# A change to a kernel

A Trainium2 kernel in raw Bass. Each change is traced through the code before it is run; then its result is given, and at the end why.

## The inputs

From the reference program:

~~~python
kernel_name = 'mk_gnn_preln_d1_gnn_r8_7c8c53'
_drawn_inputs = setup_inputs
def setup_inputs(seed: int=0):
    np.random.seed(seed)
    _w = jnp.asarray
    def _rec_inputs():
        import jax
        import jax.numpy as jnp
        _gk = jax.random.key(seed)
        x = -0.0005121 + 1.001 * jax.random.normal(jax.random.fold_in(_gk, 1), (6250, 64), jnp.float32)
        src = jax.random.randint(jax.random.fold_in(_gk, 2), (200000,), 0, 6250, jnp.int32)
        dst = jnp.minimum((6250 * jax.random.uniform(jax.random.fold_in(_gk, 3), (200000,)) ** 2.0).astype(jnp.int32), 49999)
        _o = jnp.argsort(dst, stable=True)
        src = src[_o]
        dst = dst[_o]
        edge_attr_64 = 0.000189758 + 1.00013 * jax.random.normal(jax.random.fold_in(_gk, 12), (200000, 64), jnp.float32)
        return (x, src, dst, edge_attr_64)
    x, src, dst, edge_attr_64 = _rec_inputs()
    def _L0_gnn_setup():
        import jax, jax.numpy as jnp
        import numpy as np
        N_NODES = 6250
        N_EDGES = 100000
        D_NODE = 64
        HID = 64
        N_TGT = 64
        def _init_linear(key, fan_in, fan_out):
            kw, kb = jax.random.split(key)
            bound = 1.0 / np.sqrt(fan_in)
            W = jax.random.uniform(kw, (fan_in, fan_out), minval=-bound, maxval=bound, dtype=jnp.float32)
            b = jax.random.uniform(kb, (fan_out,), minval=-bound, maxval=bound, dtype=jnp.float32)
            return (W, b)
        key = jax.random.key(seed)
        ks = jax.random.split(key, 8)
        x = jax.random.normal(ks[0], (N_NODES, D_NODE), dtype=jnp.float32)
        edge_index = jax.random.randint(ks[1], (2, N_EDGES), 0, N_NODES, dtype=jnp.int64)
        edge_attr = jax.random.normal(ks[2], (N_EDGES, HID), dtype=jnp.float32)
        u = jax.random.normal(ks[3], (1, 16), dtype=jnp.float32)
        batch = jnp.zeros((N_NODES,), dtype=jnp.int64)
        W1a, b1a = _init_linear(ks[4], D_NODE + HID, HID)
        W1b, b1b = _init_linear(ks[5], HID, HID)
        W2a, b2a = _init_linear(ks[6], D_NODE + HID, HID)
        W2b, b2b = _init_linear(ks[7], HID, N_TGT)
        return {'x': x, 'edge_index': edge_index, 'edge_attr': edge_attr, 'u': u, 'batch': batch, 'W1a': W1a, 'b1a': b1a, 'W1b': W1b, 'b1b': b1b, 'W2a': W2a, 'b2a': b2a, 'W2b': W2b, 'b2b': b2b}
    _L0_gnn_all = _L0_gnn_setup()
    _L0_gnn_in = {k: v for k, v in _L0_gnn_all.items() if k in ('u', 'W1a', 'b1a', 'W1b', 'b1b', 'W2a', 'b2a', 'W2b', 'b2b')}
    del _L0_gnn_all
    return {'x': x, 'src': src, 'dst': dst, 'edge_attr_64': edge_attr_64, 'L0_gnn_u': _L0_gnn_in['u'], 'L0_gnn_W1a': _L0_gnn_in['W1a'], 'L0_gnn_b1a': _L0_gnn_in['b1a'], 'L0_gnn_W1b': _L0_gnn_in['W1b'], 'L0_gnn_b1b': _L0_gnn_in['b1b'], 'L0_gnn_W2a': _L0_gnn_in['W2a'], 'L0_gnn_b2a': _L0_gnn_in['b2a'], 'L0_gnn_W2b': _L0_gnn_in['W2b'], 'L0_gnn_b2b': _L0_gnn_in['b2b']}
def setup_inputs(seed=0):
    import zlib
    import numpy as np
    out = dict(_drawn_inputs(seed))
    spreads = {}
    factors = {'edge_attr_64': 8.0,
     'L0_gnn_W1a': 6.748,
     'L0_gnn_b1a': 8.0,
     'L0_gnn_W1b': 2.915,
     'L0_gnn_b1b': 5.064,
     'L0_gnn_b2a': 5.473}
    for name, (base, spread) in spreads.items():
        noise = np.random.default_rng([zlib.crc32(name.encode()), seed]).standard_normal(out[name].shape)
        drawn = base * np.exp(spread * noise) if base else spread * noise
        out[name] = jnp.asarray(drawn.astype(out[name].dtype))
    for name, factor in factors.items():
        out[name] = (out[name] * factor).astype(out[name].dtype)
    return out
~~~

## The kernel

This version passes the check below. Parts that the changes do not touch are left out, as marked.

~~~python
import concourse.bass as bass
from concourse import mybir
from contextlib import ExitStack
N_NODES, D, N_EDGES = 6250, 64, 200000
# ... lines 5 to 18 stand in the diff
NODES = NT * P
# ... lines 20 to 43 stand in the diff
        def pb(name, shape, dt=f32):
            return ctx.enter_context(nc.psum_tensor(name, shape, dt))
        def sem(name):
            return ctx.enter_context(nc.semaphore(name))
        p_table = nc.dram_tensor("p_table", [NODES, D], f32).ap()
        digits = nc.dram_tensor("digits", [4, EDGES], bf16).ap()
        bases = nc.dram_tensor("bases", [1, ALL], i32).ap()
        sums = [nc.dram_tensor(f"sums{k}", [NODES, W], f32).ap() for k in range(TABLES)]
        ident = sb("ident", [P, P])
        upto = sb("upto", [P, P])
        spread = sb("spread", [4, 2, P], bf16)
        wts = sb("wts", [P, WCOLS])
# ... lines 56 to 61 stand in the diff
        xc = sb("xc", [P, NT, D])
        stat = sb("stat", [P, 3, NT])
# ... lines 64 to 93 stand in the diff
        gidx = sb("gidx", [P, RING, TPG], i32)
        grow = sb("grow", [P, RING, TPG, D])
        same = sb("same", [P, 2, TPG, P])
        rank = sb("rank", [P, 2, TPG])
        pick = sb("pick", [P, 2, TPG])
        sidx = sb("sidx", [P, RING, TPG], i32)
        rr = sb("rr", [P, 2, TPG, W])
        vv = sb("vv", [P, RING, TPG, W])
        srcs_ps = [pb(f"srcs_ps{b}", [P, 512]) for b in range(2)]
        dsts_ps = [pb(f"dsts_ps{b}", [P, 512]) for b in range(2)]
        z_ps = [pb(f"z_ps{b}", [P, 512]) for b in range(2)]
        c_ps = [pb(f"c_ps{b}", [P, 512]) for b in range(2)]
        (x_in, w_in, src_in, dst_in, rows_in0, rows_in1, digits_out, bases_out, base_in, base_row_in, ptab_out,
# ... lines 107 to 117 stand in the diff
            sem(n) for n in ("h_ready", "ht_raw", "ht_ready", "ht_kept", "p_raw", "p_ready"))
        et_in, wp_in, dig_in, gathered = ([sem(f"{n}{s}") for s in range(RING)] for n in ("et_in", "wp_in", "dig_in", "gathered"))
        scattered = [sem(f"scattered{k}") for k in range(TABLES)]
        ids_ready, onehot_ready, same_ready, z_ready, zsum_ready, gidx_ready, relu_ready, comb_ready, rows_ready, groups_ended, rank_ready = (
            sem(n) for n in ("ids_ready", "onehot_ready", "same_ready", "z_ready", "zsum_ready", "gidx_ready", "relu_ready",
# ... lines 123 to 159 stand in the diff
                    for s in range(RING):
                        g = i * RING + s
                        sp.wait_ge(z_ready, done(g + 1))
                        load(s, g + RING)
                        sp.dma_start(et[0:D, s, :], e_t[:, bass.ds((g + RING) * GE, GE)]).then_inc(et_in[s], 16)
# ... lines 165 to 180 stand in the diff
                nc.gpsimd.memset(upto[:], 1.0).then_inc(consts_ready, 1)
                nc.gpsimd.iota(trash_i[:], pattern=[[0, 1]], base=TRASH, channel_multiplier=1).then_inc(consts_ready, 1)
                nc.gpsimd.iota(wlane_i[:], pattern=[[0, 1]], base=1 - D, channel_multiplier=1).then_inc(consts_ready, 1)
                nc.gpsimd.memset(spread[:], 0.0).then_inc(consts_ready, 1)
                pool.wait_ge(consts_ready, 5)
                nc.gpsimd.affine_select(out=ident[:], in_=ident[:], compare_op=ALU.not_equal, fill=1.0, base=0,
# ... lines 187 to 207 stand in the diff
                            out=grow[:, slot, k, :], out_offset=None, in_=p_table[:, :],
                            in_offset=bass.IndirectOffsetOnAxis(ap=gidx[:, slot, k:k + 1], axis=0),
# ... lines 210 to 220 stand in the diff
                            out_offset=bass.IndirectOffsetOnAxis(ap=sidx[:, slot, k:k + 1], axis=0),
# ... lines 222 to 296 stand in the diff
                    main(z_ready)
                with act.Else():
                    main(zsum_ready)
                def mlp(b, m):
                    act.wait_ge(at_raw, done(m + 1))
                    act.wait_ge(hid_raw, done(m - 1))
                    nc.scalar.activation(at_st[:, b, :], srcs_ps[b][0:W, :], ACT.Copy).then_inc(at_ready, 1)
                    act.wait_ge(hid_raw, done(m + 1))
                    act.wait_ge(res_raw, done(m - 1))
                    nc.scalar.activation(hid_st[0:D, b, :], z_ps[b][0:D, :], ACT.Relu).then_inc(hid_ready, 1)
                turns_of_two(act, mlp)
            @block.vector
            def _(dve):
                steps = [0]
                def step(ins):
# ... lines 312 to 324 stand in the diff
                mean = stat[:, 0, :].rearrange("p (t a) -> p t a", a=1).to_broadcast([P, NT, D])
                step(nc.vector.tensor_tensor(xc[:], xs[:], mean, ALU.subtract))
                step(nc.vector.tensor_tensor(sq, xc[:], xc[:], ALU.mult))
                nc.vector.tensor_reduce(stat[:, 1, :], sq, AX.X, ALU.add).then_inc(var_ready, 1)
                dve.wait_ge(std_ready, 1)
                step(nc.vector.reciprocal(stat[:, 0, :], stat[:, 2, :]))
                def norm(b, m):
# ... lines 332 to 363 stand in the diff
                step(nc.vector.tensor_scalar(basew[:], basew[:], 1.0, None, ALU.subtract))
                def compare(slot, g):
                    b = slot % 2
                    dve.wait_ge(ids_ready, done(g + 1))
                    dve.wait_ge(z_ready, done(g - RING + 1))
                    nc.vector.tensor_scalar(et[D:P, slot, :], dsts_ps[b][D:P, :], basew[D:P, bass.ds(g, 1)], None,
                                            ALU.is_equal).then_inc(onehot_ready, 1)
                    dve.wait_ge(comb_ready, done(g - 1))
                    for k in range(TPG):
                        ins = nc.vector.scalar_tensor_tensor(
# ... lines 374 to 376 left out
                    ins.then_inc(rank_ready, 1)
                    dve.wait_ge(rank_ready, (g * 2 + 1) + START)
                    nc.vector.scalar_tensor_tensor(out=pick[:, b, :], in0=rank[:, b, :], scalar=1.0,
                                                   in1=src_t[:, bass.ds(g * TPG, TPG)], op0=ALU.is_equal,
                                                   op1=ALU.mult).then_inc(rank_ready, 1)
                    dve.wait_ge(rank_ready, (g * 2 + 2) + START)
                    dve.wait_ge(groups_ended, done(g - RING + 1))
                    nc.vector.tensor_scalar(sidx[:, slot, :], pick[:, b, :], trash[:, 0:1], None, ALU.add).then_inc(same_ready, 1)
                def add(slot, turn, g):
                    b = slot % 2
# ... lines 387 to 417 stand in the diff
                    nc.vector.tensor_tensor(a_st[:, b, :, :], total[:, bass.ds(m * TPG, TPG), :], rcount, ALU.mult).then_inc(a_ready, 1)
                def result(b, m):
                    dve.wait_ge(res_raw, done(m + 1))
# ... lines 421 to 448 stand in the diff
                    t.then_inc(ht_raw, 1)
                def p_rows(b, m):
                    pe.wait_ge(ht_ready, done(m + 1))
                    pe.wait_ge(p_ready, done(m - 1))
                    for k in range(TPG):
# ... lines 454 to 475 stand in the diff
                    pe.wait_ge(same_ready, done(g - 1))
                    nc.tensor.matmul(dsts_ps[b][:], spread[:, 1, :], dig[:, slot, :], start=True, stop=True)
                    nc.tensor.matmul(srcs_ps[b][:], spread[:, 0, :], dig[:, slot, :], start=True, stop=True).then_inc(ids_ready, 1)
                def z(slot, turn, g):
                    b = slot % 2
                    pe.wait_ge(et_in[slot], (turn + 1) * 16)
                    pe.wait_ge(wp_in[slot], (turn + 1) * 16)
                    pe.wait_ge(relu_ready, done(g - 1))
                    pe.wait_ge(onehot_ready, done(g + 1))
                    for k in range(TPG):
                        t = nc.tensor.matmul(z_ps[b][:, k * D:(k + 1) * D], et[:, slot, k * P:(k + 1) * P], wp[:, slot, :],
                                             start=True, stop=True)
                    t.then_inc(z_ready, 1)
                def combine(slot, g):
                    b = slot % 2
                    pe.wait_ge(same_ready, done(g + 1))
                    pe.wait_ge(relu_ready, done(g + 1))
                    pe.wait_ge(rows_ready, done(g - 1))
                    for k in range(TPG):
                        t = nc.tensor.matmul(c_ps[b][:, k * W:(k + 1) * W], same[:, b, k, :], rr[:, b, k, :],
                                             start=True, stop=True)
# ... lines 497 to 512 stand in the diff
                    pe.sem_inc(pe_past, 1)
                    for k in range(TPG):
                        t = nc.tensor.transpose(srcs_ps[b][0:W, k * P:(k + 1) * P], a_st[:, b, k, :], ident[:])
                    t.then_inc(at_raw, 1)
                def mlp(b, m):
                    pe.wait_ge(at_ready, done(m + 1))
                    pe.wait_ge(hid_ready, done(m - 1))
                    nc.tensor.matmul(z_ps[b][0:D, :], wts[0:W, C_W2A_TOP:C_W2A_TOP + D], ht[:, bass.ds(m * GE, GE)],
                                     start=True, stop=False)
                    nc.tensor.matmul(z_ps[b][0:D, :], wc[:], at_st[:, b, :], start=False, stop=True).then_inc(hid_raw, 1)
                    pe.wait_ge(hid_ready, done(m + 1))
                    pe.wait_ge(res_ready, done(m - 1))
                    for k in range(TPG):
# ... lines 526 to 532 stand in the diff
    import concourse.bacc as bacc
    from concourse.bass_utils import run_bass_kernel_spmd
    more = EDGES - N_EDGES
    e_t = np.pad(np.asarray(edge_attr_64), ((0, more), (0, 0))).T
    src_p = np.pad(np.asarray(src), (0, more), constant_values=PAD_NODE)
# ... lines 538 to 550 stand in the diff
    nc = bacc.Bacc("TRN2", target_bir_lowering=False, num_devices=1)
    args = [nc.dram_tensor(n, a.shape, mybir.dt.from_np(a.dtype), kind="ExternalInput").ap() for n, a in arrays.items()]
# ... lines 553 to 556 left out
~~~

## The check

Each version is built for the chip and then run in the instruction-level simulator with its race detector on. The run must end, and the outputs must be finite and agree with the reference within bounds. A version can fail by a data race, a semaphore race, a deadlock, NaN or inf, wrong values, a read of memory that it has not written, or a refusal by the build. The simulator fills memory that was never written with NaN and refuses most reads of bytes that still belong to an earlier tile.

## Change 1, to the kernel above

~~~diff
--- before.py
+++ after.py
@@ -5,14 +5,15 @@
 P = 128
 TPG = 4
 GE = P * TPG
-RING = 4
-TURNS = -(-N_EDGES // (GE * RING))
-GROUPS = TURNS * RING
-EXTRA = 8
-ALL = GROUPS + EXTRA
+RING = 6
+GROUPS = -(-N_EDGES // GE)
+TURNS = GROUPS // RING
+LEFT = GROUPS % RING
+ROWG = 4
+ROWP = -(-(GROUPS + RING) // ROWG)
+ALL = ROWP * ROWG
 EDGES = ALL * GE
 COLS = EDGES // P
-ROWP = ALL // RING
 NT = -(-N_NODES // P)
 NT += -NT % TPG
 NTURNS = NT // TPG
@@ -20,24 +21,25 @@
 W = D + 1
 PAD_NODE = N_NODES
 TRASH = N_NODES + 1
-REUSE = 1
-TABLES = TPG * REUSE
+TABLES = 6
+LAG = -(-TABLES // TPG)
 WIN = P - D
 START = RING + 1
 EPS = 1e-5
 C_W1A_TOP = 0
 C_W1A_BOT = C_W1A_TOP + D
-C_W1B_T = C_W1A_BOT + RING * D
+C_W1B_T = C_W1A_BOT + D
 C_W2A_TOP = C_W1B_T + W
 C_W2A_BOT = C_W2A_TOP + D
 C_W2B = C_W2A_BOT + D
 WCOLS = C_W2B + D
+CHUNKS = [(0, 1)] + [(m, m + 4) for m in range(1, NTURNS, 4)]
 def done(n):
     return n + START
 def gnn_kernel(nc, x, e_t, src_col, dst_col, src_row, dst_row, weights, out):
     f32, i32, bf16 = mybir.dt.float32, mybir.dt.int32, mybir.dt.bfloat16
     ALU, ACT, AX = mybir.AluOpType, mybir.ActivationFunctionType, mybir.AxisListType
-    assert TRASH + P <= NODES
+    assert TRASH + P <= NODES and RING * TPG % TABLES == 0 and RING % 2 == 0 and NTURNS % 4 == 1
     with ExitStack() as ctx:
         def sb(name, shape, dt=f32):
             return ctx.enter_context(nc.sbuf_tensor(name, shape, dt))
@@ -56,6 +58,7 @@
         wc = sb("wc", [W, D])
         trash_i = sb("trash_i", [P, 1], i32)
         trash = sb("trash", [P, 1])
+        untrash = sb("untrash", [P, 1])
         epsb = sb("epsb", [P, 1])
         ones = sb("ones", [ROWP, P])
         xs = sb("xs", [P, NT, D])
@@ -64,30 +67,27 @@
         h_st = sb("h_st", [P, 2, TPG, D])
         ht_st = sb("ht_st", [W, 2, GE])
         ht = sb("ht", [W, NODES])
-        tab = [sb(f"tab{k}", [P, NT * W]) for k in range(4)]
+        tab = [sb(f"tab{k}", [P, NT * W]) for k in range(TABLES)]
         a_st = sb("a_st", [P, 2, TPG, W])
         at_st = sb("at_st", [W, 2, GE])
-        hid_st = sb("hid_st", [W, 2, GE])
-        sq = tab[1][:, 0:NT * D].rearrange("p (t d) -> p t d", d=D)
+        hid_st = ht_st
+        sq = tab[5][:, 0:NT * D].rearrange("p (t d) -> p t d", d=D)
         srcf = sb("srcf", [P, COLS])
         src_t = sb("src_t", [P, COLS])
-        dsti = sb("dsti", [P, COLS], i32)
+        dsti = tab[5][:, 0:COLS].bitcast(i32)
         basew = sb("basew", [P, ALL])
         base_i = sb("base_i", [P, ALL], i32)
         wlane_i = sb("wlane_i", [P, 1], i32)
         wlane = sb("wlane", [P, 1])
-        glow = sb("glow", [ROWP, 2, RING])
-        glow_i = sb("glow_i", [ROWP, RING], i32)
-        wide = sb("wide", [ROWP, RING])
+        glow = sb("glow", [ROWP, 2, ROWG])
+        glow_i = sb("glow_i", [ROWP, ROWG], i32)
+        wide = sb("wide", [ROWP, ROWG])
         wides = sb("wides", [ROWP, 1])
         fits = sb("fits", [P, 1])
         fits_i = sb("fits_i", [P, 1], i32)
         ids_i = src_t[:].bitcast(i32)
-        row_i = [sb(f"row_i{r}", [ROWP, RING * GE], i32) for r in range(2)]
-        dig_i = tab[3][0:ROWP, 0:RING * GE].bitcast(i32)
-        dig_j = tab[2][0:ROWP, 0:RING * GE].bitcast(i32)
-        dig_b = sb("dig_b", [ROWP, 4, RING * GE], bf16)
-        dstf = tab[1][0:ROWP, 0:RING * GE]
+        row_i = [tab[1 + r][0:ROWP, 0:ROWG * GE].bitcast(i32) for r in range(2)]
+        row_d = [tab[3 + r][0:ROWP, 0:ROWG * GE].bitcast(bf16).rearrange("p (d c) -> p d c", d=2) for r in range(2)]
         et = sb("et", [P, RING, GE])
         wp = sb("wp", [P, RING, D])
         dig = sb("dig", [4, RING, GE], bf16)
@@ -107,11 +107,13 @@
          res_out) = (
             sem(n) for n in ("x_in", "w_in", "src_in", "dst_in", "rows_in0", "rows_in1", "digits_out", "bases_out",
                              "base_in", "base_row_in", "ptab_out", "res_out"))
-        sums_in = [sem(f"sums_in{k}") for k in range(TABLES)]
+        sums_in = [sem(f"sums_in{c}") for c in range(len(CHUNKS))]
         rows_in = [rows_in0, rows_in1]
-        zeros_ready, consts_ready, ones_ready, digits_ready, bases_ready, wides_ready, fits_raw, flag_ready, wc_raw, wc_ready = (
-            sem(n) for n in ("zeros_ready", "consts_ready", "ones_ready", "digits_ready", "bases_ready", "wides_ready",
+        hi_ready, lo_ready = ([sem(f"{n}{r}") for r in range(2)] for n in ("hi_ready", "lo_ready"))
+        zeros_ready, consts_ready, ones_ready, src_ready, bases_ready, wides_ready, fits_raw, flag_ready, wc_raw, wc_ready = (
+            sem(n) for n in ("zeros_ready", "consts_ready", "ones_ready", "src_ready", "bases_ready", "wides_ready",
                              "fits_raw", "flag_ready", "wc_raw", "wc_ready"))
+        pool_sum, ht_ones = sem("pool_sum"), sem("ht_ones")
         dve_step, var_ready, std_ready, pool_past, pe_past = (
             sem(n) for n in ("dve_step", "var_ready", "std_ready", "pool_past", "pe_past"))
         h_ready, ht_raw, ht_ready, ht_kept, p_raw, p_ready = (
@@ -123,37 +125,55 @@
                              "comb_ready", "rows_ready", "groups_ended", "rank_ready"))
         total_ready, a_ready, at_raw, at_ready, hid_raw, hid_ready, res_raw, res_ready = (
             sem(n) for n in ("total_ready", "a_ready", "at_raw", "at_ready", "hid_raw", "hid_ready", "res_raw", "res_ready"))
+        def ended(t):
+            return 16 * (1 + len(range(t, GROUPS * TPG, TABLES)))
+        def main_loop(eng, step):
+            with eng.Fori(0, TURNS) as i:
+                for s in range(RING):
+                    step(s, i, i * RING + s)
+            for s in range(LEFT):
+                step(s, TURNS, TURNS * RING + s)
         def turns_of_two(eng, turn):
             with eng.Fori(0, NTURNS // 2) as i:
                 for b in range(2):
                     turn(b, i * 2 + b)
             if NTURNS % 2:
                 turn(0, NTURNS - 1)
+        def one_ahead(eng, first, second):
+            first(0, 0)
+            with eng.Fori(0, NTURNS // 2) as i:
+                for b in range(2):
+                    first(1 - b, i * 2 + b + 1)
+                    second(b, i * 2 + b)
+            second(0, NTURNS - 1)
         with nc.Block() as block:
             @block.sync
             def _(sp):
+                sp.dma_start(row_i[0], dst_row).then_inc(rows_in[0], 16)
                 sp.dma_start(xs[:], x.rearrange("(p t) d -> p t d", t=NT)).then_inc(x_in, 16)
-                for r, row in enumerate((dst_row, src_row)):
-                    sp.dma_start(row_i[r][:], row).then_inc(rows_in[r], 16)
+                sp.dma_start(row_i[1], src_row).then_inc(rows_in[1], 16)
                 sp.dma_start(wts[:], weights).then_inc(w_in, 16)
-                sp.dma_start(dsti[:], dst_col).then_inc(dst_in, 16)
                 for s in range(RING):
                     sp.dma_start(et[0:D, s, :], e_t[:, s * GE:(s + 1) * GE]).then_inc(et_in[s], 16)
                 sp.wait_ge(bases_ready, 1)
-                sp.dma_start(bases.rearrange("a (p r) -> (a p) r", r=RING), glow_i[:]).then_inc(bases_out, 16)
-                sp.wait_ge(digits_ready, 2)
-                sp.dma_start(digits[2:4].rearrange("r (p c) -> p r c", p=ROWP), dig_b[:, 2:4, :]).then_inc(digits_out, 16)
-                sp.wait_ge(digits_ready, 4)
-                sp.dma_start(digits[0:2].rearrange("r (p c) -> p r c", p=ROWP), dig_b[:, 0:2, :]).then_inc(digits_out, 16)
+                sp.dma_start(bases.rearrange("a (p r) -> (a p) r", r=ROWG), glow_i[:]).then_inc(bases_out, 16)
                 sp.wait_ge(bases_out, 16)
                 sp.dma_start(base_i[:], bases.to_broadcast([P, ALL])).then_inc(base_in, 16)
+                table, half = p_table.rearrange("(p t) d -> p t d", t=NT), NTURNS // 2
+                for m, n in ((0, half), (half, NTURNS)):
+                    sp.wait_ge(p_ready, done(n))
+                    sp.dma_start(table[:, m * TPG:n * TPG, :], xc[:, m * TPG:n * TPG, :]).then_inc(ptab_out, 16)
+                for r, at in enumerate((2, 0)):
+                    sp.wait_ge(hi_ready[r], 1)
+                    sp.wait_ge(lo_ready[r], 1)
+                    sp.dma_start(digits[at:at + 2].rearrange("d (p c) -> p d c", p=ROWP), row_d[r]).then_inc(digits_out, 16)
                 sp.wait_ge(base_in, 16)
                 sp.wait_ge(digits_out, 32)
+                sp.wait_ge(ptab_out, 32)
                 def load(slot, g):
                     base = sp.value_load(base_i[0:1, bass.ds(g, 1)], min_val=0, max_val=N_NODES - 1)
                     sp.dma_start(dig[:, slot, :], digits[:, bass.ds(g * GE, GE)]).then_inc(dig_in[slot], 16)
                     sp.dma_start(wp[D:P, slot, :], p_table[bass.ds(base, WIN), :]).then_inc(wp_in[slot], 16)
-                sp.wait_ge(ptab_out, 16)
                 for s in range(RING):
                     load(s, s)
                 with sp.Fori(0, TURNS) as i:
@@ -165,16 +185,23 @@
                 for s in range(RING):
                     for ring in (et_in, wp_in, dig_in):
                         sp.wait_ge(ring[s], 16 * (TURNS + 1))
-                for k in range(TABLES):
-                    sp.wait_ge(scattered[k], 16 * (GROUPS // REUSE + 1))
-                    sp.dma_start(tab[k][:], sums[k].rearrange("(p t) w -> p (t w)", t=NT)).then_inc(sums_in[k], 16)
-                sp.wait_ge(res_ready, done(NTURNS))
+                sp.wait_ge(relu_ready, done(GROUPS + 1))
+                for t in range(TABLES):
+                    sp.wait_ge(scattered[t], ended(t))
+                for c, (m, n) in enumerate(CHUNKS):
+                    for t in range(TABLES):
+                        sp.dma_start(tab[t][:, m * TPG * W:n * TPG * W],
+                                     sums[t].rearrange("(p t) w -> p (t w)", t=NT)[:, m * TPG * W:n * TPG * W]
+                                     ).then_inc(sums_in[c], 16)
                 full = N_NODES // NT
                 rest = N_NODES - full * NT
-                sp.dma_start(out[0:full * NT, :].rearrange("(p t) d -> p t d", t=NT), xc[0:full, :, :]).then_inc(res_out, 16)
+                rows = out[0:full * NT, :].rearrange("(p t) d -> p t d", t=NT)
+                for m, n in ((0, CHUNKS[-1][0]), CHUNKS[-1]):
+                    sp.wait_ge(res_ready, done(n))
+                    sp.dma_start(rows[:, m * TPG:n * TPG, :], xc[0:full, m * TPG:n * TPG, :]).then_inc(res_out, 16)
                 sp.dma_start(out[full * NT:, :].rearrange("(p t) d -> p t d", t=rest),
                              xc[full:full + 1, 0:rest, :]).then_inc(res_out, 16)
-                sp.wait_ge(res_out, 32)
+                sp.wait_ge(res_out, 48)
             @block.gpsimd
             def _(pool):
                 nc.gpsimd.memset(ident[:], 0.0).then_inc(consts_ready, 1)
@@ -187,21 +214,22 @@
                                         pattern=[[-1, P]], channel_multiplier=1).then_inc(consts_ready, 1)
                 nc.gpsimd.affine_select(out=upto[:], in_=upto[:], compare_op=ALU.is_ge, fill=0.0, base=0,
                                         pattern=[[-1, P]], channel_multiplier=1).then_inc(consts_ready, 1)
-                nc.gpsimd.affine_select(out=spread[:], in_=spread[:], compare_op=ALU.not_equal, fill=float(P), base=0,
+                nc.gpsimd.affine_select(out=spread[:], in_=spread[:], compare_op=ALU.not_equal, fill=1.0, base=0,
                                         pattern=[[-2, 2], [0, P]], channel_multiplier=1).then_inc(consts_ready, 1)
                 pool.wait_ge(consts_ready, 8)
                 nc.gpsimd.affine_select(out=spread[:], in_=spread[:], compare_op=ALU.not_equal, fill=1.0, base=-1,
                                         pattern=[[-2, 2], [0, P]], channel_multiplier=1).then_inc(consts_ready, 1)
+                nc.gpsimd.tensor_copy(trash[:], trash_i[:]).then_inc(consts_ready, 1)
+                nc.gpsimd.tensor_copy(wlane[:], wlane_i[:]).then_inc(consts_ready, 1)
+                pool.wait_ge(consts_ready, 11)
+                nc.gpsimd.tensor_scalar(untrash[:], trash[:], -1.0, None, ALU.mult).then_inc(consts_ready, 1)
                 nc.gpsimd.memset(tab[0][:], 0.0).then_inc(zeros_ready, 1)
                 pool.wait_ge(zeros_ready, 1)
+                pool.wait_ge(x_in, 16)
                 for k in range(TABLES):
                     pool.dma_start(sums[k].rearrange("(p t) w -> p (t w)", t=NT), tab[0][:]).then_inc(scattered[k], 16)
-                pool.sem_inc(ht_kept, START)
-                def keep(b, m):
-                    pool.wait_ge(ht_ready, done(m + 1))
-                    nc.gpsimd.tensor_copy(ht[:, bass.ds(m * GE, GE)], ht_st[:, b, :]).then_inc(ht_kept, 1)
-                pool.wait_ge(ones_ready, 5)
-                turns_of_two(pool, keep)
+                pool.wait_ge(consts_ready, 12)
+                nc.gpsimd.memset(ht[D:W, :], 1.0).then_inc(ht_ones, 1)
                 def gather(slot):
                     for k in range(TPG):
                         nc.gpsimd.indirect_dma_start(
@@ -210,11 +238,11 @@
                         ).then_inc(gathered[slot], 16)
                 def scatter(slot, turn, g):
                     for k in range(TPG):
-                        t = (slot % REUSE) * TPG + k
+                        before, t = divmod(slot * TPG + k, TABLES)
                         if k == 0:
                             pool.wait_ge(same_ready, done(g + 1))
                             pool.wait_ge(rows_ready, done(g + 1))
-                        pool.wait_ge(scattered[t], (turn * (RING // REUSE) + slot // REUSE + 1) * 16)
+                        pool.wait_ge(scattered[t], (turn * (RING * TPG // TABLES) + before + 1) * 16)
                         pool.sem_inc(pool_past, 1)
                         nc.gpsimd.indirect_dma_start(
                             out=sums[t][:, :],
@@ -222,75 +250,76 @@
                             in_=vv[:, slot, k, :], in_offset=None, compute_op=ALU.add,
                         ).then_inc(scattered[t], 16)
                     pool.sem_inc(groups_ended, 1)
-                pool.sem_inc(groups_ended, START - REUSE)
+                pool.sem_inc(groups_ended, START - LAG)
                 pool.wait_ge(flag_ready, 1)
                 fit = pool.value_load(fits_i[0:1, 0:1], min_val=0, max_val=1)
                 with pool.If(fit == 1):
-                    with pool.Fori(0, TURNS) as i:
-                        for s in range(RING):
-                            scatter(s, i, i * RING + s)
+                    main_loop(pool, scatter)
                 with pool.Else():
-                    pool.wait_ge(ptab_out, 16)
-                    pool.wait_ge(gidx_ready, done(0))
+                    pool.dma_start(dsti, dst_col).then_inc(dst_in, 16)
+                    pool.wait_ge(ptab_out, 32)
+                    pool.wait_ge(gidx_ready, done(1))
                     for s in range(RING - 1):
                         gather(s)
-                    with pool.Fori(0, TURNS) as i:
-                        for s in range(RING):
-                            g = i * RING + s
-                            pool.wait_ge(gidx_ready, done(g))
-                            pool.wait_ge(zsum_ready, done(g))
-                            pool.sem_inc(pool_past, 1)
-                            gather((s + RING - 1) % RING)
-                            scatter(s, i, g)
-                    for s in range(RING - 1):
-                        pool.wait_ge(gathered[s], 16 * TPG * (TURNS + 1))
-                    pool.wait_ge(gathered[RING - 1], 16 * TPG * TURNS)
+                    def both(slot, turn, g):
+                        pool.wait_ge(gidx_ready, done(g + 1))
+                        pool.wait_ge(zsum_ready, done(g))
+                        pool.sem_inc(pool_past, 1)
+                        gather((slot + RING - 1) % RING)
+                        scatter(slot, turn, g)
+                    main_loop(pool, both)
+                    for s in range(RING):
+                        pool.wait_ge(gathered[s], 16 * TPG * len(range(s, GROUPS + RING - 1, RING)))
+                for c, (m, n) in enumerate(CHUNKS):
+                    part = slice(m * TPG * W, n * TPG * W)
+                    pool.wait_ge(sums_in[c], 16 * TABLES)
+                    for t in (4, 5):
+                        nc.gpsimd.tensor_tensor(tab[3][:, part], tab[3][:, part], tab[t][:, part], ALU.add).then_inc(pool_sum, 1)
+                        pool.wait_ge(pool_sum, 2 * c + t - 3)
             @block.scalar
             def _(act):
                 act.dma_start(ids_i, src_col).then_inc(src_in, 16)
                 act.sem_inc(ht_ready, START)
-                act.sem_inc(p_ready, START)
+                act.sem_inc(ht_kept, START)
                 act.sem_inc(relu_ready, START)
                 act.sem_inc(rows_ready, START)
                 act.sem_inc(at_ready, START)
                 act.sem_inc(hid_ready, START)
+                for r in range(2):
+                    act.wait_ge(rows_in[r], 16)
+                    nc.scalar.activation(row_d[r][:, 0, :], row_i[r], ACT.Copy).then_inc(hi_ready[r], 1)
+                act.wait_ge(src_in, 16)
+                nc.scalar.activation(srcf[:], ids_i, ACT.Copy).then_inc(src_ready, 1)
+                act.wait_ge(src_ready, 1)
+                act.wait_ge(consts_ready, 12)
+                nc.scalar.activation(src_t[:], srcf[:], ACT.Identity, bias=untrash[:]).then_inc(src_ready, 1)
                 act.wait_ge(w_in, 16)
-                act.wait_ge(ones_ready, 1)
+                bottom = wts[0:D, C_W1A_BOT:C_W1A_BOT + D].rearrange("p (r d) -> p r d", r=1).to_broadcast([D, RING, D])
+                nc.scalar.activation(wp[0:D, :, :], bottom, ACT.Copy).then_inc(wc_ready, 1)
+                act.wait_ge(wc_raw, 1)
+                nc.scalar.activation(wc[:], c_ps[0][0:W, 0:D], ACT.Copy).then_inc(wc_ready, 1)
+                act.wait_ge(ones_ready, 4)
                 act.wait_ge(var_ready, 1)
                 nc.scalar.activation(stat[:, 2, :], stat[:, 1, :], ACT.Sqrt, bias=epsb[:], scale=1.0 / D).then_inc(std_ready, 1)
-                def p_rows(b, m):
+                def h_keep(b, m):
                     act.wait_ge(ht_raw, done(m + 1))
-                    act.wait_ge(ht_kept, done(m - 1))
                     act.wait_ge(p_raw, done(m - 1))
                     nc.scalar.activation(ht_st[0:D, b, :], srcs_ps[b][0:D, :], ACT.Relu).then_inc(ht_ready, 1)
-                def p_keep(b, m):
-                    act.wait_ge(p_raw, done(m + 1))
-                    nc.scalar.activation(xc[:, bass.ds(m * TPG, TPG), :],
-                                         z_ps[b][:, 0:TPG * D].rearrange("p (t d) -> p t d", d=D), ACT.Copy).then_inc(p_ready, 1)
-                def p_turn(b, m):
-                    p_rows(b, m)
-                    p_keep(b, m)
-                turns_of_two(act, p_turn)
-                act.wait_ge(p_ready, done(NTURNS))
-                act.dma_start(p_table.rearrange("(p t) d -> p t d", t=NT), xc[:]).then_inc(ptab_out, 16)
-                nc.scalar.activation(wp[0:D, :, :], wts[0:D, C_W1A_BOT:C_W1A_BOT + RING * D].rearrange("p (r d) -> p r d", d=D),
-                                     ACT.Copy).then_inc(wc_ready, 1)
-                act.wait_ge(wc_raw, 1)
-                nc.scalar.activation(wc[:], c_ps[0][0:W, 0:D], ACT.Copy).then_inc(wc_ready, 1)
+                    nc.scalar.activation(ht[0:D, bass.ds(m * GE, GE)], srcs_ps[b][0:D, :], ACT.Relu).then_inc(ht_kept, 1)
+                turns_of_two(act, h_keep)
                 def main(summed):
                     def relu(b, g):
                         act.wait_ge(summed, done(g + 1))
                         nc.scalar.activation(rr[:, b, :, 0:D], z_ps[b][:, 0:TPG * D].rearrange("p (t d) -> p t d", d=D),
                                              ACT.Relu).then_inc(relu_ready, 1)
+                    def step(slot, turn, g):
+                        act.wait_ge(comb_ready, done(g + 1))
+                        act.wait_ge(groups_ended, done(g - RING + 1))
+                        nc.scalar.activation(vv[:, slot, :, :], c_ps[slot % 2][:, 0:TPG * W].rearrange("p (t w) -> p t w", w=W),
+                                             ACT.Copy).then_inc(rows_ready, 1)
+                        relu((slot + 1) % 2, g + 1)
                     relu(0, 0)
-                    with act.Fori(0, TURNS) as i:
-                        for s in range(RING):
-                            g = i * RING + s
-                            act.wait_ge(comb_ready, done(g + 1))
-                            act.wait_ge(groups_ended, done(g - RING + 1))
-                            nc.scalar.activation(vv[:, s, :, :], c_ps[s % 2][:, 0:TPG * W].rearrange("p (t w) -> p t w", w=W),
-                                                 ACT.Copy).then_inc(rows_ready, 1)
-                            relu((s + 1) % 2, g + 1)
+                    main_loop(act, step)
                 act.wait_ge(flag_ready, 1)
                 fit = act.value_load(fits_i[0:1, 0:1], min_val=0, max_val=1)
                 with act.If(fit == 1):
@@ -312,13 +341,20 @@
                     steps[0] += 1
                     ins.then_inc(dve_step, 1)
                     dve.wait_ge(dve_step, steps[0])
-                for s in (h_ready, onehot_ready, same_ready, zsum_ready, gidx_ready, rank_ready, a_ready, res_ready):
+                for s in (h_ready, p_ready, onehot_ready, same_ready, zsum_ready, gidx_ready, rank_ready, a_ready, res_ready):
                     dve.sem_inc(s, START)
                 nc.vector.memset(epsb[:], EPS).then_inc(ones_ready, 1)
                 nc.vector.memset(ones[:], 1.0).then_inc(ones_ready, 1)
-                for st in (ht_st, hid_st):
-                    nc.vector.memset(st[D:W, :, :], 1.0).then_inc(ones_ready, 1)
+                nc.vector.memset(ht_st[D:W, :, :], 1.0).then_inc(ones_ready, 1)
                 nc.vector.memset(rr[:, :, :, D:W], 1.0).then_inc(ones_ready, 1)
+                dve.wait_ge(rows_in[0], 16)
+                by_group = row_i[0].rearrange("p (r c) -> p r c", r=ROWG)
+                step(nc.vector.tensor_reduce(glow[:, 0, :], by_group, AX.X, ALU.min))
+                nc.vector.tensor_copy(glow_i[:], glow[:, 0, :]).then_inc(bases_ready, 1)
+                step(nc.vector.tensor_reduce(glow[:, 1, :], by_group, AX.X, ALU.max))
+                step(nc.vector.tensor_tensor(wide[:], glow[:, 1, :], glow[:, 0, :], ALU.subtract))
+                step(nc.vector.tensor_scalar(wide[:], wide[:], float(WIN - 1), None, ALU.is_gt))
+                nc.vector.tensor_reduce(wides[:], wide[:], AX.X, ALU.add).then_inc(wides_ready, 1)
                 dve.wait_ge(x_in, 16)
                 step(nc.vector.tensor_reduce(stat[:, 0, :], xs[:], AX.X, ALU.add))
                 step(nc.vector.tensor_scalar(stat[:, 0, :], stat[:, 0, :], 1.0 / D, None, ALU.mult))
@@ -332,32 +368,20 @@
                     dve.wait_ge(ht_raw, done(m - 1))
                     rstd = stat[:, 0, bass.ds(m * TPG, TPG)].rearrange("p (t a) -> p t a", a=1).to_broadcast([P, TPG, D])
                     nc.vector.tensor_tensor(h_st[:, b, :, :], xc[:, bass.ds(m * TPG, TPG), :], rstd, ALU.mult).then_inc(h_ready, 1)
-                turns_of_two(dve, norm)
-                dve.wait_ge(rows_in[0], 16)
-                step(nc.vector.tensor_copy(dstf, row_i[0][:]))
-                by_group = dstf.rearrange("p (r c) -> p r c", r=RING)
-                step(nc.vector.tensor_reduce(glow[:, 0, :], by_group, AX.X, ALU.min))
-                nc.vector.tensor_copy(glow_i[:], glow[:, 0, :]).then_inc(bases_ready, 1)
-                step(nc.vector.tensor_reduce(glow[:, 1, :], by_group, AX.X, ALU.max))
-                for r, at in enumerate((2, 0)):
-                    dve.wait_ge(rows_in[r], 16)
-                    nc.vector.tensor_scalar(dig_i, row_i[r][:], 7, None, ALU.arith_shift_right)
-                    step(nc.vector.tensor_scalar(dig_j, row_i[r][:], P - 1, None, ALU.bitwise_and))
-                    nc.vector.tensor_copy(dig_b[:, at, :], dig_i).then_inc(digits_ready, 1)
-                    nc.vector.tensor_copy(dig_b[:, at + 1, :], dig_j).then_inc(digits_ready, 1)
-                    dve.wait_ge(digits_ready, 2 * r + 2)
-                step(nc.vector.tensor_tensor(wide[:], glow[:, 1, :], glow[:, 0, :], ALU.subtract))
-                step(nc.vector.tensor_scalar(wide[:], wide[:], float(WIN - 1), None, ALU.is_gt))
-                nc.vector.tensor_reduce(wides[:], wide[:], AX.X, ALU.add).then_inc(wides_ready, 1)
+                def p_keep(b, m):
+                    dve.wait_ge(p_raw, done(m + 1))
+                    nc.vector.tensor_scalar(xc[:, bass.ds(m * TPG, TPG), :],
+                                            z_ps[b][:, 0:TPG * D].rearrange("p (t d) -> p t d", d=D), 1.0, None,
+                                            ALU.mult).then_inc(p_ready, 1)
+                one_ahead(dve, norm, p_keep)
+                for r in range(2):
+                    dve.wait_ge(hi_ready[r], 1)
+                    nc.vector.tensor_tensor(row_d[r][:, 1, :], row_i[r], row_d[r][:, 0, :], ALU.subtract).then_inc(lo_ready[r], 1)
                 dve.wait_ge(fits_raw, 1)
                 step(nc.vector.tensor_scalar(fits[:], c_ps[1][:, 0:1], 0.0, None, ALU.is_equal))
                 nc.vector.tensor_copy(fits_i[:], fits[:]).then_inc(flag_ready, 1)
-                dve.wait_ge(consts_ready, 9)
-                dve.wait_ge(src_in, 16)
-                nc.vector.tensor_copy(wlane[:], wlane_i[:])
-                nc.vector.tensor_copy(trash[:], trash_i[:])
-                step(nc.vector.tensor_copy(srcf[:], ids_i))
-                step(nc.vector.tensor_scalar(src_t[:], srcf[:], trash[:, 0:1], None, ALU.subtract))
+                dve.wait_ge(consts_ready, 12)
+                dve.wait_ge(src_ready, 2)
                 dve.wait_ge(base_in, 16)
                 step(nc.vector.tensor_copy(basew[:], base_i[:]))
                 step(nc.vector.tensor_scalar(basew[:], basew[:], wlane[:, 0:1], fits[:, 0:1], ALU.add, ALU.mult))
@@ -387,31 +411,34 @@
                     dve.wait_ge(z_ready, done(g + 1))
                     dve.wait_ge(gathered[slot], (turn + 1) * (16 * TPG))
                     z = z_ps[b][:, 0:TPG * D].rearrange("p (t d) -> p t d", d=D)
+                    nc.vector.tensor_scalar(gidx[:, slot, :], dsti[:, bass.ds((g + RING) * TPG, TPG)], 1.0, None,
+                                            ALU.mult).then_inc(gidx_ready, 1)
                     nc.vector.tensor_tensor(z, z, grow[:, slot, :, :], ALU.add).then_inc(zsum_ready, 1)
-                    nc.vector.tensor_copy(gidx[:, slot, :], dsti[:, bass.ds((g + RING) * TPG, TPG)]).then_inc(gidx_ready, 1)
                 fit = dve.value_load(fits_i[0:1, 0:1], min_val=0, max_val=1)
                 with dve.If(fit == 1):
                     compare(0, 0)
-                    with dve.Fori(0, TURNS) as i:
-                        for s in range(RING):
-                            compare((s + 1) % RING, i * RING + s + 1)
+                    main_loop(dve, lambda slot, turn, g: compare((slot + 1) % RING, g + 1))
                 with dve.Else():
                     dve.wait_ge(dst_in, 16)
                     nc.vector.tensor_copy(gidx[:].rearrange("p r t -> p (r t)"), dsti[:, 0:RING * TPG]).then_inc(gidx_ready, 1)
                     compare(0, 0)
                     add(0, 0, 0)
-                    with dve.Fori(0, TURNS) as i:
-                        for s in range(RING):
-                            g = i * RING + s
-                            compare((s + 1) % RING, g + 1)
-                            add((s + 1) % RING, i + (s + 1) // RING, g + 1)
-                dve.wait_ge(sums_in[0], 16)
-                for k in range(1, TABLES):
-                    dve.wait_ge(sums_in[k], 16)
-                    step(nc.vector.tensor_tensor(tab[0][:], tab[0][:], tab[k][:], ALU.add))
+                    def compare_add(slot, turn, g):
+                        compare((slot + 1) % RING, g + 1)
+                        add((slot + 1) % RING, turn + (slot + 1) // RING, g + 1)
+                    main_loop(dve, compare_add)
                 total = tab[0][:].rearrange("p (t w) -> p t w", w=W)
-                step(nc.vector.tensor_scalar(stat[:, 1, :], total[:, :, D], 1.0, None, ALU.max))
-                step(nc.vector.reciprocal(stat[:, 2, :], stat[:, 1, :]))
+                def sum_tables(c):
+                    m, n = CHUNKS[c]
+                    part = slice(m * TPG * W, n * TPG * W)
+                    tiles = slice(m * TPG, n * TPG)
+                    dve.wait_ge(sums_in[c], 16 * TABLES)
+                    for t in (1, 2):
+                        step(nc.vector.tensor_tensor(tab[0][:, part], tab[0][:, part], tab[t][:, part], ALU.add))
+                    dve.wait_ge(pool_sum, 2 * (c + 1))
+                    step(nc.vector.tensor_tensor(tab[0][:, part], tab[0][:, part], tab[3][:, part], ALU.add))
+                    step(nc.vector.tensor_scalar(stat[:, 1, tiles], total[:, tiles, D], 1.0, None, ALU.max))
+                    step(nc.vector.reciprocal(stat[:, 2, tiles], stat[:, 1, tiles]))
                 def mean_of(b, m):
                     dve.wait_ge(at_raw, done(m - 1))
                     rcount = stat[:, 2, bass.ds(m * TPG, TPG)].rearrange("p (t a) -> p t a", a=1).to_broadcast([P, TPG, W])
@@ -421,28 +448,28 @@
                     nc.vector.tensor_tensor(xc[:, bass.ds(m * TPG, TPG), :],
                                             c_ps[b][:, 0:TPG * D].rearrange("p (t d) -> p t d", d=D),
                                             xs[:, bass.ds(m * TPG, TPG), :], ALU.add).then_inc(res_ready, 1)
+                sum_tables(0)
                 mean_of(0, 0)
-                def res_turn(b, m):
-                    mean_of(1 - b, m + 1)
-                    result(b, m)
-                with dve.Fori(0, (NTURNS - 1) // 2) as i:
-                    for b in range(2):
-                        res_turn(b, i * 2 + b)
-                if NTURNS % 2 == 0:
-                    res_turn(0, NTURNS - 2)
+                for c in range(1, len(CHUNKS)):
+                    sum_tables(c)
+                    with dve.Fori(0, 2) as i:
+                        for b in range(2):
+                            m = CHUNKS[c][0] + i * 2 + b
+                            mean_of(1 - b, m)
+                            result(b, m - 1)
                 result((NTURNS - 1) % 2, NTURNS - 1)
             @block.tensor
             def _(pe):
                 for s in (ht_raw, p_raw, ids_ready, z_ready, comb_ready, at_raw, hid_raw, res_raw):
                     pe.sem_inc(s, START)
-                pe.wait_ge(consts_ready, 9)
-                pe.wait_ge(ones_ready, 5)
+                pe.wait_ge(consts_ready, 12)
+                pe.wait_ge(ones_ready, 4)
                 pe.wait_ge(w_in, 16)
                 nc.tensor.matmul(c_ps[0][0:W, 0:D], wts[0:D, C_W1B_T:C_W1B_T + W], wts[0:D, C_W2A_BOT:C_W2A_BOT + D],
                                  start=True, stop=True).then_inc(wc_raw, 1)
                 def transposes(b, m):
                     pe.wait_ge(h_ready, done(m + 1))
-                    pe.wait_ge(ht_ready, done(m - 1))
+                    pe.wait_ge(ht_kept, done(m - 1))
                     pe.sem_inc(pe_past, 1)
                     for k in range(TPG):
                         t = nc.tensor.transpose(srcs_ps[b][0:D, k * P:(k + 1) * P], h_st[:, b, k, :], ident[:])
@@ -454,22 +481,13 @@
                         t = nc.tensor.matmul(z_ps[b][:, k * D:(k + 1) * D], ht_st[:, b, k * P:(k + 1) * P],
                                              wts[0:W, C_W1A_TOP:C_W1A_TOP + D], start=True, stop=True)
                     t.then_inc(p_raw, 1)
-                def one_ahead(first, second):
-                    first(0, 0)
-                    with pe.Fori(0, (NTURNS - 1) // 2) as i:
-                        for b in range(2):
-                            first(1 - b, i * 2 + b + 1)
-                            second(b, i * 2 + b)
-                    if NTURNS % 2 == 0:
-                        first(1, NTURNS - 1)
-                        second(0, NTURNS - 2)
-                    second((NTURNS - 1) % 2, NTURNS - 1)
-                one_ahead(transposes, p_rows)
                 pe.wait_ge(wides_ready, 1)
                 nc.tensor.matmul(c_ps[1][:, 0:1], ones[:], wides[:], start=True, stop=True).then_inc(fits_raw, 1)
+                one_ahead(pe, transposes, p_rows)
                 pe.wait_ge(wc_ready, 2)
                 pe.wait_ge(flag_ready, 1)
                 pe.wait_ge(p_ready, done(NTURNS))
+                pe.wait_ge(ht_kept, done(NTURNS))
                 def ids(slot, turn, g):
                     b = slot % 2
                     pe.wait_ge(dig_in[slot], (turn + 1) * 16)
@@ -497,16 +515,15 @@
                     t.then_inc(comb_ready, 1)
                 ids(0, 0, 0)
                 z(0, 0, 0)
-                with pe.Fori(0, TURNS) as i:
-                    for s in range(RING):
-                        g = i * RING + s
-                        nxt, turn = (s + 1) % RING, i + (s + 1) // RING
-                        ids(nxt, turn, g + 1)
-                        combine(s, g)
-                        z(nxt, turn, g + 1)
+                def group(slot, turn, g):
+                    nxt, its_turn = (slot + 1) % RING, turn + (slot + 1) // RING
+                    ids(nxt, its_turn, g + 1)
+                    combine(slot, g)
+                    z(nxt, its_turn, g + 1)
+                main_loop(pe, group)
                 pe.wait_ge(relu_ready, done(GROUPS + 1))
                 pe.wait_ge(same_ready, done(GROUPS + 1))
-                pe.wait_ge(ht_kept, done(NTURNS))
+                pe.wait_ge(ht_ones, 1)
                 def mean_t(b, m):
                     pe.wait_ge(a_ready, done(m + 1))
                     pe.wait_ge(at_ready, done(m - 1))
@@ -526,7 +543,7 @@
                         t = nc.tensor.matmul(c_ps[b][:, k * D:(k + 1) * D], hid_st[:, b, k * P:(k + 1) * P],
                                              wts[0:W, C_W2B:C_W2B + D], start=True, stop=True)
                     t.then_inc(res_raw, 1)
-                one_ahead(mean_t, mlp)
+                one_ahead(pe, mean_t, mlp)
 def kernel(x, src, dst, edge_attr_64, L0_gnn_u, L0_gnn_W1a, L0_gnn_b1a, L0_gnn_W1b, L0_gnn_b1b, L0_gnn_W2a, L0_gnn_b2a,
            L0_gnn_W2b, L0_gnn_b2b):
     import numpy as np
@@ -538,13 +555,13 @@
     dst_p = np.pad(np.asarray(dst), (0, more), mode="edge")
     w1a, w1b, w2a, w2b = (np.asarray(w) for w in (L0_gnn_W1a, L0_gnn_W1b, L0_gnn_W2a, L0_gnn_W2b))
     b1a, b1b, b2a, b2b = (np.asarray(b)[None] for b in (L0_gnn_b1a, L0_gnn_b1b, L0_gnn_b2a, L0_gnn_b2b))
-    parts = [np.concatenate([w1a[:D], b1a])] + [w1a[D:]] * RING + [np.concatenate([w1b, b1b]).T, np.concatenate([w2a[:D], b2a]), w2a[D:],
+    parts = [np.concatenate([w1a[:D], b1a])] + [w1a[D:]] + [np.concatenate([w1b, b1b]).T, np.concatenate([w2a[:D], b2a]), w2a[D:],
                                                                   np.concatenate([w2b, b2b])]
     arrays = {
         "x": np.pad(np.asarray(x), ((0, NODES - N_NODES), (0, 0))),
         "e_t": e_t,
         "src_col": src_p.reshape(COLS, P).T, "dst_col": dst_p.reshape(COLS, P).T,
-        "src_row": src_p.reshape(ROWP, RING * GE), "dst_row": dst_p.reshape(ROWP, RING * GE),
+        "src_row": src_p.reshape(ROWP, ROWG * GE), "dst_row": dst_p.reshape(ROWP, ROWG * GE),
         "weights": np.concatenate([np.pad(p, ((0, P - len(p)), (0, 0))) for p in parts], axis=1),
     }
     arrays = {"in_" + n: np.ascontiguousarray(a) for n, a in arrays.items()}
~~~

### Trace

1. Hunks in order.
- Constants: RING 6, GROUPS 391, TURNS 65, LEFT 1, ROWG 4, ROWP 100, ALL 400, COLS 1600, NT 52, NTURNS 13, TABLES 6, LAG 2, START 7, CHUNKS (0,1),(1,5),(5,9),(9,13).
- Buffers: new `untrash`; six `tab`; `hid_st = ht_st`; `sq` and `dsti` in tab[5]; `row_i` in tab[1], tab[2]; `row_d` in tab[3], tab[4].
- Semaphores: `sums_in` per chunk, `hi_ready`, `lo_ready`, `src_ready`, `pool_sum`, `ht_ones`; helpers `ended`, `main_loop`, `one_ahead`.
- sync: load order; p_table stored in two halves; digits from `row_d`; drain waits; chunked sums loads; three out stores.
- gpsimd: spread fill 1.0; trash, wlane, untrash; `ht[D:W]` memset; scatter over six tables; `dsti` load in Else; pool adds.
- scalar: hi digits, `srcf`, `src_t`, `wp` top, `wc`, `h_keep`; `main_loop`.
- vector: glow block first; `p_keep`; lo digits; `add` order; `sum_tables`.
- tensor: waits 12, 4, `ht_kept`, `ht_ones`; fits matmul earlier.
- Host: one W1a bottom copy; rows of width ROWG*GE.

2. SBUF, bytes per partition: ident and upto 1024, spread 512, wts 385*4=1540, wc 256, ones 512, xs and xc 26624, stat 624, h_st 2048, ht_st 4096, ht 26624, tab 6*13520=81120, a_st 2080, at_st 4096, srcf and src_t 12800, basew and base_i 3200, et 12288, wp 1536, dig 6144, grow 6144, same 4096, rr 2080, vv 6240, gidx, sidx, rank, pick 256, small ones about 100. Total about 206,040. The Trainium skill, "SBUF — State Buffer", gives about 208 KiB usable; over 6 KiB remain.

3. Digits. hi is bf16(id), lo is id − hi. For ids below 8192 the bf16 spacing is at most 32, so |lo| is below 32 and exact; spread of 1.0 on both rows sums hi+lo in fp32. `row_d[r]` is [100, 2, 2048] bf16 = 8192 bytes, inside tab. `at` 2 takes dst (r=0), matching `spread[:, 1, :]`. The digits DMA waits `hi_ready[r]` and `lo_ready[r]`.

4. Counts. `consts_ready`: 5, 8, 9, then 11, 12. `ones_ready`: four memsets, waits are 4. `act.wait_ge(src_ready, 1)` orders `srcf` read of `ids_i` before `src_t` is overwritten in the same bytes. `untrash` read follows wait 12.

5. Prologue cycle? DVE glow needs `rows_in[0]` only; PE: wc matmul, fits matmul after `wides_ready`, then transposes. ACT: wc copy, Sqrt after `var_ready`, `h_keep`. DVE `norm(m+1)` waits ht_raw done(m), `p_keep(m)` waits p_raw done(m+1); PE p_rows(m) waits ht_ready done(m+1), p_ready done(m−1). Each wait points backward. `one_ahead`: 6 trips give first 1..12, second 0..11, then second(0,12), bank 12%2=0. `p_keep(m)` overwrites xc tile m after `norm(m)` read it: chain h_ready, ht_raw, ht_ready, p_raw closes it. `srcs_ps[b]` reuse waits `ht_kept` done(m−1), the last reader.

6. p_table store: tiles 0..24 after p_ready done(6), 24..52 after done(13). Readers wait `ptab_out` 32, both DMAs.

7. Scatter tables. Per turn 24 scatters, 4 per table. Slot 0: t 0..3, before 0; slot 1: t 4,5,0,1; k=2 has before 1, wait (turn*4+2)*16, covering the zero fill plus one scatter. Total 1564 = 260*6+4; leftover slot 0 turn 65 waits 261*16, ended(0)=262*16, ended(4)=261*16. Consistent.

8. `vv`/`sidx` reuse. Writer of g waits groups_ended ≥ g+2; the counter is 5 after zero groups, so scatter(g−4) has passed. Needed: completion of group g−6, indices j..j+3; indices j+6..j+9 wait on them, and scatter(g−4) covers j+8..j+11, earlier groups before. Closed. g=0 needs 2 ≤ 5.

9. Drain on sync. Slot 0 receives 1+65 loads: groups 0, 6, …, 390; the printed Fori loads g+6 up to 395. Group 391 sits in slot 1, turn 65, needs 66*16: loaded by g=385. Group 390 slot 0 turn 65 likewise. `e_t` columns up to 396*512 ≤ EDGES. `relu_ready` done(392): relu for 0..391 is 392 increments. Reached.

10. Sums loads over tab[1..5]. Is each earlier user finished? tab[1], tab[2] `row_i`: ACT hi copy, DVE reduces and lo; tab[3], tab[4]: digits DMA, `digits_out` 32 waited by sp, which implies hi and lo. The glow max reduce precedes lo on DVE behind `step` waits. tab[0]: zero-fill reads done via `scattered`. tab[5] `sq`: reduce done at `var_ready`, upstream of p_ready.

11. Which branch? dst = 6250·u²; near the top 512 sorted edges span 2·6250·512/200000 = 32 nodes, under 63. `wides` sums to 0, fit = 1. The Else branch (`dsti`, gathers) does not run. Its `dsti` load is still ordered after `sq` through `flag_ready`.

12. Sums phase. Six DMAs per chunk on one semaphore, waited at the full 96. Pool: c=0 waits 1, 2; c=3 waits 7, 8. DVE waits `pool_sum` 2(c+1) before reading tab[3]. `stat[:, 1]` rewrite is long after Sqrt.

13. Final loop banks. c=1: m=1, b=0: mean_of(1,1), result(0,0); m=2: mean_of(0,2), result(1,1). Starts 1, 5, 9 are odd, so parity holds; last result(0,12). `mean_of(m)` waits at_raw done(m−1), which covers the transposes of m−2. PE mean_t(m+1) precedes mlp(m); DVE mean_of(m+1) precedes result(m). No cycle. Out stores: tiles 0..36 after done(9), 36..52 after done(13); the third follows that wait; 48 total. `result` writes xc long after `ptab_out`, chained via sp loads.

14. `hid_st = ht_st`. Row D holds 1.0 for both uses. ACT writes rows 0:D in `mlp` after PE p_rows reads; hid_raw comes from later PE matmuls, and matmuls finish in order per the Trainium skill, "TensorE: Matmul & The Clock Gate". `ht[D:W]` by Pool, `ht[0:D]` by ACT: disjoint partitions; PE waits `ht_ones` and `ht_kept` done(13).

15. PSUM at handover. `fits` reads c_ps[1] after `fits_raw`; `wc` reads c_ps[0]; PE waits `wc_ready` 2 and `flag_ready` before combine. `ids(0)` writes srcs_ps[0] after ht_kept done(13). `wp[0:D]` is covered by `wc_ready` 2.

16. Neighbours without a wait. `tensor_copy(glow_i, glow[:,0])` follows a step; the next reduce writes `glow[:,1]`. `p_keep` reads z_ps[b] while PE writes z_ps[1−b]. In `h_keep` two ACT reads share a bank on one engine. `stat[:,0]` reduce follows unrelated `wides`. `trash` copy reads `trash_i` after wait 5. The memset of `ht` touches nothing shared.

17. Legality. Int32 inputs to ACT Copy, `tensor_reduce` and mixed `tensor_tensor`; both inputs start at partition 0. DVE converts integers to fp32, exact below 2^24. The Trainium skill does not say whether ACT takes int32 input; `help` text of `bitcast` to bf16 is not printed. Pool adds are SBUF only. `bases.rearrange` is 100×4.

18. Weighing. No certain fault appears. The riskiest new access is the sums load over `row_i`, `row_d` and `sq`, closed by `sp.wait_ge(digits_out, 32)` and the `scattered` waits. Residual risk lies in build limits and int32 operands. The forecast is a pass.

Verdict before the run: it passes the check (chance of passing: 66 in 100).

### Result

The version failed with a data race.

~~~text
RaceCondition: Serialization hazard (Pool instruction with Q7 core 0 writing SBUF partitions 64-79 then Pool instruction with Q7 core 4 writing SBUF partitions 64-79): the earlier instruction is Pool instruction #25 and engine Pool is only synchronized with Pool instructions through #18 when the current instruction issues; two Q7 cores both reading, or both writing, the same 16 SBUF partitions at the same time can corrupt data and hang the Pool engine (seen on trn2 hardware). Make the Pool engine wait for the earlier instruction's completion before it issues the current one.
Earlier instruction:
I-444 :  PL Memset wait:S[consts_ready]>=12 out=[dt.float32@ht_set+425984:[[6656, 1], [1, 6656]]] mode=Const constant=1065353216  update:S[ht_ones]++1
Current instruction:
I-1037 :  PL TensorTensor wait:S[sums_in0]>=96 out=[dt.float32@tab3_set:[[3380, 128], [1, 260]]] in=[dt.float32@tab3_set:[[3380, 128], [1, 260]], dt.float32@tab4_set:[[3380, 128], [1, 260]]] op=AluOpType.add  update:S[pool_sum]++1
~~~

## Trying a fix

The added `nc.gpsimd.memset(ht[D:W, :], 1.0)` covers only partition 64. Cores are counted from the operand's start partition, so core 0 writes there, in the group 64-79. The chunk-0 add on `tab[3]` starts at partition 0, so core 4 writes 64-79. Different buffers do not help: the hazard is per core and partition group. The memset is Pool instruction #25, yet Pool is synchronized only through #18. `ht_ones` is awaited by `pe` alone; before the add Pool waits `flag_ready`, `same_ready`, `rows_ready`, scatter counts and `sums_in[0]`, none carrying that completion. Pool needs its own wait on `ht_ones`. Right after the memset it guards every later Pool instruction, in both branches. Earlier Pool work is covered by `zeros_ready` and `consts_ready` 12; the adds wait on `pool_sum`.

~~~diff
--- before.py
+++ after.py
@@ -231,4 +231,5 @@
                 pool.wait_ge(consts_ready, 12)
                 nc.gpsimd.memset(ht[D:W, :], 1.0).then_inc(ht_ones, 1)
+                pool.wait_ge(ht_ones, 1)
                 def gather(slot):
                     for k in range(TPG):
~~~

The memset is the only increment of `ht_ones`, so a wait for 1 means it has completed before any add issues. The memset depends on nothing Pool does later, so no cycle arises, and `pe.wait_ge(ht_ones, 1)` still holds. No buffer or semaphore is added. The build and the run reached the chunk-0 add; the remaining risk is a hidden fault in the later chunk sums, the shared `ht_st`, the output stores or the values. A pass is likely. Chance of passing: 84 in 100.

The patched version passed the check.

The pass bears out the missing Pool wait; the values agree too, though the patched version was not run on a chip. The patch cures the fault: completion of the memset is now really awaited. Placed directly after it, the wait also holds the scatters, which need no such order. A wait just before `for c, (m, n) in enumerate(CHUNKS):` would also order the adds. The Else branch did not run.

## Why change 1 failed

The deciding rule is the one the message states: two Q7 cores must not both read, or both write, the same 16 partitions unordered, whichever tensors these belong to. The Trainium skill, "GPSIMD Engine Reference", says consecutive Pool instructions are no barrier between cores. The message reports corruption and hangs on trn2. Before the change, the `keep` copies started at partition 0, and no Pool compute followed them.

The trace in hindsight. Step 16 went wrong: "The memset of `ht` touches nothing shared." It compared tensors and bytes, not the cores that serve them. Step 14 checked the memset only against ACT ("disjoint partitions") and PE's wait. Step 12 counted `pool_sum` but did not ask which earlier Pool instructions were still unawaited at the first add.

The printed gpsimd block shows the gap. The Pool compute instructions counted on `consts_ready`, `zeros_ready` and `pool_sum` are each covered by a later Pool wait; in the failing version `ht_ones` had none. Its memset is also the one Pool compute instruction there that starts at partition 64.

The byte total (206,040) and the counts in steps 7, 8, 9 and 12 recount correctly. The trace named no second fault, and the passing run shows none; step 18 ranked the wrong access as riskiest.

To carry over. When the operands of two Pool compute instructions start at different partitions, so that different cores read, or write, the same 16 partitions, check that Pool waits for the earlier one's completion, directly or through a semaphore that is ordered after it, before it issues the later one. This applies even when the tensors differ. Another engine's wait on the earlier one's semaphore is not enough unless Pool in turn waits for something ordered after that wait.
